# The kernel's tail: loads of x, h and top rows for the last eight chunks, the order of their final combines, and their stores to the output over two DMA queues

A Trainium2 kernel in Tile, reviewed for correctness before it was run.

## The reference

~~~python
import numpy as np
import jax
import jax.numpy as jnp
def _softmax(x, axis=-1):
    return jax.nn.softmax(x, axis=axis)
def _gelu(x):
    return jax.nn.gelu(x, approximate=True)
def _silu(x):
    return jax.nn.silu(x)
def _sigmoid(x):
    return jax.nn.sigmoid(x)
def _layernorm(x, axis=-1, eps=1e-05):
    m = jnp.mean(x, axis=axis, keepdims=True)
    v = jnp.var(x, axis=axis, keepdims=True)
    return (x - m) / jnp.sqrt(v + eps)
def _scatter_add(tgt, idx, src, axis=0):
    return tgt.at[idx].add(src)
def _segment_sum(src, seg, n):
    return jax.ops.segment_sum(src, seg, n)
kernel_name = 'mk_gnn_preln_d1_gnn_r8_3a1a56'
def setup_inputs(seed: int=0):
    np.random.seed(seed)
    _w = jnp.asarray
    def _rec_inputs():
        import jax
        import jax.numpy as jnp
        _gk = jax.random.key(seed)
        x = -0.0009044 + 1 * jax.random.normal(jax.random.fold_in(_gk, 1), (12500, 32), jnp.float32)
        src = jax.random.randint(jax.random.fold_in(_gk, 2), (400000,), 0, 12500, jnp.int32)
        dst = jax.random.randint(jax.random.fold_in(_gk, 3), (400000,), 0, 12500, jnp.int32)
        _o = jnp.argsort(dst, stable=True)
        src = src[_o]
        dst = dst[_o]
        edge_attr_32 = 0.000196303 + 1.00016 * jax.random.normal(jax.random.fold_in(_gk, 11), (400000, 32), jnp.float32)
        return (x, src, dst, edge_attr_32)
    x, src, dst, edge_attr_32 = _rec_inputs()
    def _L0_gnn_setup():
        import jax, jax.numpy as jnp
        import numpy as np
        N_NODES = 6250
        N_EDGES = 100000
        X_DIM = 32
        E_DIM = 32
        HID = 64
        OUT = 32
        key = jax.random.key(seed)
        ks = jax.random.split(key, 6)
        x = jax.random.normal(ks[0], (N_NODES, X_DIM), dtype=jnp.float32)
        edge_index = jax.random.randint(ks[1], (2, N_EDGES), 0, N_NODES, dtype=jnp.int64)
        edge_attr = jax.random.normal(ks[2], (N_EDGES, E_DIM), dtype=jnp.float32)
        in_dim = 2 * X_DIM + E_DIM
        W1 = jax.random.normal(ks[3], (in_dim, HID), dtype=jnp.float32) * (1.0 / np.sqrt(in_dim))
        b1 = jnp.zeros((HID,), dtype=jnp.float32)
        W2 = jax.random.normal(ks[4], (HID, OUT), dtype=jnp.float32) * (1.0 / np.sqrt(HID))
        b2 = jnp.zeros((OUT,), dtype=jnp.float32)
        return {'x': x, 'edge_index': edge_index, 'edge_attr': edge_attr, 'W1': W1, 'b1': b1, 'W2': W2, 'b2': b2}
    _L0_gnn_all = _L0_gnn_setup()
    _L0_gnn_in = {k: v for k, v in _L0_gnn_all.items() if k in ('W1', 'b1', 'W2', 'b2')}
    del _L0_gnn_all
    return {'x': x, 'src': src, 'dst': dst, 'edge_attr_32': edge_attr_32, 'L0_gnn_W1': _L0_gnn_in['W1'], 'L0_gnn_b1': _L0_gnn_in['b1'], 'L0_gnn_W2': _L0_gnn_in['W2'], 'L0_gnn_b2': _L0_gnn_in['b2']}
def reference(x, src, dst, edge_attr_32, L0_gnn_W1, L0_gnn_b1, L0_gnn_W2, L0_gnn_b2):
    import jax
    import jax.numpy as jnp
    def _L0_gnn_ref(x, edge_index, edge_attr, W1, b1, W2, b2):
        import jax, jax.numpy as jnp
        import numpy as np
        N_NODES = 6250
        N_EDGES = 100000
        X_DIM = 32
        E_DIM = 32
        HID = 64
        OUT = 32
        num_nodes = x.shape[0]
        rol, col = (edge_index[0], edge_index[1])
        e_feat = jnp.concatenate([x[rol], x[col], edge_attr], axis=-1)
        h = jax.nn.relu(e_feat @ W1 + b1)
        v = h @ W2 + b2
        x_cand = jax.ops.segment_max(v, col, num_segments=num_nodes)
        return jnp.maximum(x_cand, x[:, -v.shape[-1]:])
    edge_index = jnp.stack([src, dst])
    h = jnp.maximum(_layernorm(x, axis=-1), 0.0)
    x = x + _L0_gnn_ref(h, edge_index, edge_attr_32, L0_gnn_W1, L0_gnn_b1, L0_gnn_W2, L0_gnn_b2)
    return x
_drawn_inputs = setup_inputs
def setup_inputs(seed=0):
    import zlib
    import numpy as np
    out = dict(_drawn_inputs(seed))
    spreads = {'L0_gnn_b1': (0.0, 0.1), 'L0_gnn_b2': (0.0, 0.1)}
    factors = {}
    for name, (base, spread) in spreads.items():
        noise = np.random.default_rng([zlib.crc32(name.encode()), seed]).standard_normal(out[name].shape)
        drawn = base * np.exp(spread * noise) if base else spread * noise
        out[name] = jnp.asarray(drawn.astype(out[name].dtype))
    for name, factor in factors.items():
        out[name] = (out[name] * factor).astype(out[name].dtype)
    return out
~~~

## The kernel before

This version passed the check below.

Parts that the change does not touch are left out, as marked.

~~~python
from contextlib import ExitStack
import concourse.bass as bass
import concourse.tile as tile
from concourse import mybir
from concourse.masks import make_identity
from concourse._compat import with_exitstack
F32 = mybir.dt.float32
F32R = mybir.dt.float32r
F16 = mybir.dt.float16
BF16 = mybir.dt.bfloat16
I32 = mybir.dt.int32
AF = mybir.ActivationFunctionType
ALU = mybir.AluOpType
AX = mybir.AxisListType
DRAM = bass.MemoryType.DRAM
PSUM = bass.MemoryType.PSUM
SP = mybir.EngineType.SP
PE = mybir.EngineType.PE
DVE = mybir.EngineType.DVE
ACT = mybir.EngineType.Activation
POOL = mybir.EngineType.Pool
P = 128
N = 12500
E = 400000
D = 32
HID = 64
NT = 98
NP = P * NT
NS = 4
W = 32
ROWS = 24
SHIFT = 8
C = 512
J = C // P
K = C // D
HALF = K // 2
NCH = 196
S = NCH * C
SE = E // NS
TS = S // P
EP = NS * S
KEYS = 4
LOAD = 4
A1 = 7
A0 = NT // A1
MM = 4
MMC = range(2, NCH - 2)
FIFTHS = 76
MMX = [13 + 2 * (k * 90 // FIFTHS) for k in range(FIFTHS)]
RAW = 2
TILES = len(MMC) * MM
PLACES = TILES + len(MMX)
SLOTS = 112
PAD = 56
PAD_HOT = 24
PAD_ZERO = 80
SOME = 3
AHEAD = 4
BLOCK = 14
NB = NCH // BLOCK
PACK = 8
I = C // PACK
PAIRS = BLOCK // 2
FIRST = 16
LATE = NCH - 8
END = LATE - 16
PIECE = 2 * A0
GP = 3
HELD = {0: (3, 'b1'), 1: (3, 'lv'), 2: (3, 'b1 max'), 3: (3, 'b2'), 4: (3, 'b2 max'), 5: (3, 'b3'), 6: (3, 'b3 max'),
        9: (3, 'n0'), 10: (2, 'l2'), 11: (2, 'ea'), 12: (2, 'ht'), 13: (2, 'scan'), 15: (2, 'a1'), 16: (2, 'relu'),
        17: (2, 'a2'), 19: (2, 'a1 max'), 20: (2, 'a3'), 21: (2, 'tr'), 22: (2, 'b0'), 23: (2, 'a3 max')}
BANKS = 7
SOON = {(3, 0): 'a0', (3, 6): 'a2', (4, 0): 'a3', (4, 6): 'b0', (5, 0): 'b1', (5, 6): 'b2'}
ROUND = 12582912.0
LOW = 2.0 ** 100
BY_ACT = range(A1 - 3, A1)
BY_ACT_LATE = range(A1 - 5, A1)
ZERO = 392
WEIGHTS = 6 * HID + D + 2
EPS = 1e-5
# ... lines 81 to 83 left out
def gnn_kernel(ctx, tc, x, src, src_mm, src_x, src_t, dst, dst_end, dst_ext, lo, lo_c, ends_b, edge_attr, weights, w1, w2, b2, out):
    nc = tc.nc
    const = ctx.enter_context(tc.tile_pool(name="const", bufs=1))
    dram = ctx.enter_context(tc.tile_pool(name="dram", bufs=1, space=DRAM))
    gathered = ctx.enter_context(tc.tile_pool(name="gathered", bufs=14))
    h_d = dram.tile([NP, D], F32, name="h_d")
    q_d = dram.tile([NP, HID], F32, name="q_d")
    pen_d = dram.tile([EP], BF16, name="pen_d")
    top_d = dram.tile([NP, D], F32, name="top_d")
    key_d = dram.tile([(TILES + len(MMX)) * P], F16, name="key_d")
    acc_d = dram.tile([NP, D], F32, name="acc_d")
    v_d = dram.tile([P, D], F32, name="v_d")
    src_i = const.tile([P, NCH, K], I32, name="src_i")
    nc.sync.dma_start(src_i[:, :MMC.start].rearrange("p c t -> p (c t)"), src[:, :MMC.start * K])
    xs = const.tile([P, NT, D], F32, name="xs")
# ... lines 99 to 106 left out
    lo_i = const.tile([1, NCH, NS], I32, name="lo_i")
    nc.sync.dma_start(lo_i, lo_c.rearrange("(o c) s -> o c s", o=1))
    ident = const.tile([P, P], F32, name="ident")
    make_identity(nc, ident)
    counts = const.tile([P, W + A1 + A0], F32, name="counts")
# ... lines 112 to 117 left out
    below = const.tile([P, NCH // 2, 2], F32, name="below")
    key_n = const.tile([P, A1], F32, name="key_n")
    nc.gpsimd.iota(key_n, pattern=[[-1, A1]], base=0, channel_multiplier=-A1,
                   allow_small_or_imprecise_dtypes=True)
    hs = const.tile([P, 2, A1, D, A0], F32R, name="hs")
    start = const.tile([P, 2], F32, name="start")
# ... lines 124 to 126 left out
    place_k = const.tile([P, TILES + SLOTS], F32, name="place_k")[:, :PLACES]
    src_xi = const.tile([P, SLOTS], I32, name="src_xi")[:, :len(MMX)]
    nc.sync.dma_start(src_xi, src_x)
    wt = const.tile([P, WEIGHTS], F32, name="wt")
# ... lines 131 to 137 left out
    ones_p = const.tile([P, P], F32, name="ones")
    nc.vector.memset(ones_p, 1.0)
    ones = ones_p[:, :1]
    eps = const.tile([P, 1], F32, name="eps")
    nc.vector.memset(eps, EPS)
    bad = const.tile([P, NB + 5, 3], F32, name="bad")
    nc.vector.memset(bad[:, NB:], 0.0)
    general_i = const.tile([1, 1], I32, name="general_i")
    def gather(c):
        n = min(K - MM * (c in MMC), (SE - c * C) // D) - (c in MMX)
        parts = []
        for k in range(0, n, SOME):
            parts.append(gathered.tile([P, SOME, D], F32, name="gh"))
# ... lines 151 to 156 left out
    if PAD:
        const.tile([P, PAD], F32, name="pad")
    early = ctx.enter_context(tc.tile_pool(name="early", bufs=2))
    raws = []
    def raw_gather(i):
        raws.append(early.tile([P, HALF, D], F32, name="xg", bufs=3))
# ... lines 163 to 169 left out
    early_ps = ctx.enter_context(tc.tile_pool(name="early_ps", bufs=1, space=PSUM))
    ctx.enter_context(tc.manual_schedule(engines={SP, PE, DVE, ACT, POOL}))
    consts = early_ps.tile([P, C], F32, name="consts")[:, :W + A1 + A0]
# ... lines 173 to 192 left out
    def bank(name):
        return ring[0].tile([P, C], F32, name=name, tag="bank", bufs=BANKS)
# ... lines 195 to 208 left out
    def load_key_x(c):
        if c in MMX:
            small = early.tile([P, P // 2 + A0], F32, name="kx", bufs=2)
# ... lines 212 to 214 left out
    def one_hot_x(c):
        if c in MMX:
            key, mask, spaces = extras[c]
            for k in range(0, A1, 2):
                if k:
                    spaces.append(early.tile([P, HALF, D], F32R, name="xg", bufs=3).rearrange("p k d -> p (k d)"))
                else:
                    spaces.append(early.tile([P, ZERO], F32R, name="zero", bufs=1)[:, :2 * P])
# ... lines 223 to 228 left out
    def load_keys(c, queue=nc.scalar):
        if c in MMC and (c - MMC.start) % KEYS == 0:
            n = min(KEYS, MMC.stop - c)
            kb = early.tile([P, KEYS, MM * P], F16, name="kb", bufs=2)
# ... lines 233 to 236 left out
    def hot_of(c):
        if PAD_HOT and not hots:
            early.tile([P, PAD_HOT], F32, name="pad_hot", bufs=1)
        if c not in hots:
            hots[c] = early.tile([P, A1, MM * P], F32R, name="hot", bufs=2)
# ... lines 242 to 252 left out
    def one_hots_act(c):
        if c not in MMC:
            return
        for k in by_act(c):
            away = early.tile([P, MM * P], F32, name="away", bufs=2)
            nc.scalar.activation(away, keys[c], AF.Square, bias=key_n[:, k:k + 1])
            nc.scalar.activation(hot_of(c)[:, k], away, AF.Relu, bias=ones, scale=-1.0)
    def mask_of(c):
        if c in MMC:
            masks[c] = early.tile([P, MM, A0], F32, name="mask", bufs=2)
# ... lines 263 to 266 left out
    def tile(c, m):
        if c not in MMC or m == MM and c not in MMX:
            return
        if m == 0:
            mm_rows[c] = early.tile([P, MM, D], F32, name="gm", bufs=4)
# ... lines 272 to 287 left out
        one = early.tile([P, D, A0], F32, name="one", bufs=2)
# ... lines 289 to 291 left out
    def to_features(c, part):
# ... lines 293 to 295 left out
        if c not in hts:
            hts[c] = early.tile([P, K, D], F32, name="ht", bufs=4)
# ... lines 298 to 314 left out
    def load_block(b, queue=nc.scalar):
        edges = early.tile([P, 2, NS * PAIRS, PACK], I32, name="di")
        queue.dma_start(edges, dst[:, b])
        ends = early.tile([P, 2, NS * PAIRS], I32, name="ends")
# ... lines 319 to 322 left out
    def make_block(b):
        di, dn, lo_b, hi_b = loaded_b.pop(b)
        n = NS * PAIRS
        step = early.tile([P, 2, n, PACK], F32, name="step", bufs=1)
        full, step = step[:, 0], step[:, 1]
        wide = early.tile([P, 2, n], F32, name="wide", bufs=1)
        one_at, wide = wide[:, 0], wide[:, 1]
        nc.vector.tensor_tensor(full, di, lo_b[:, :, None].to_broadcast([P, n, PACK]), op=ALU.subtract)
        nc.vector.tensor_tensor(step, di, dn, op=ALU.is_gt)
        nc.vector.tensor_reduce(bad[:, b, 0:1], step, axis=AX.XY, op=ALU.max)
        nc.vector.tensor_tensor(step, di, dn, op=ALU.not_equal)
        nc.vector.scalar_tensor_tensor(full, full, 1.0, step, op0=ALU.add, op1=ALU.mult)
        nc.vector.tensor_reduce(one_at, full, axis=AX.X, op=ALU.max)
        nc.vector.tensor_reduce(wide, step, axis=AX.X, op=ALU.add)
        nc.vector.tensor_reduce(bad[:, b, 2:3], wide, axis=AX.X, op=ALU.max)
        nc.vector.tensor_tensor(wide, hi_b, lo_b, op=ALU.subtract)
        nc.vector.tensor_reduce(bad[:, b, 1:2], wide, axis=AX.X, op=ALU.max)
        at = ats[b] = early.tile([P, n, 2], F32, name="at")
        nc.vector.memset(at, 0.0)
# ... lines 342 to 344 left out
    def make_end(di, dn, lo_b):
        at = ats["end"] = early.tile([P, 2 * NS, J], F32, name="at_end", bufs=1)
        step = early.tile([P, 2, NS * PAIRS, PACK], F32, name="step", bufs=1)[:, 0].rearrange("p a b -> p (a b)")
        step = step[:, :2 * NS * J].rearrange("p (a j) -> p a j", j=J)
        nc.vector.tensor_tensor(at, di, lo_b, op=ALU.subtract)
        nc.vector.tensor_tensor(step, di, dn, op=ALU.is_gt)
        nc.vector.tensor_reduce(bad[:, NB + 2, 0:1], step, axis=AX.XY, op=ALU.max)
        nc.vector.tensor_tensor(step, di, dn, op=ALU.not_equal)
        nc.vector.scalar_tensor_tensor(at, at, 1.0, step, op0=ALU.add, op1=ALU.mult)
    raw_sq = {}
    def raw_turn(i):
        if i // 2 not in hts:
            hts[i // 2] = early.tile([P, K, D], F32, name="ht", bufs=4)
# ... lines 358 to 360 left out
    with tc.tile_pool(name="nodes", bufs=1) as pool, tc.tile_pool(name="nodes_ps", bufs=2, space=PSUM) as ps:
        sp = pool.tile([P, TILES + len(MMX)], I32, name="sp")
        nc.scalar.dma_start(sp, src_mm)
        load_block(0, nc.sync)
        if PAD_ZERO:
            early.tile([P, PAD_ZERO], F32, name="pad_zero", bufs=1)
        zero = early.tile([P, ZERO], F32, name="zero", bufs=1)
        nc.vector.memset(zero, 0.0)
        h = pool.tile([P, NT, D], F32, name="h")
        sq = pool.tile([P, NT, D], F32, name="sq")
        lo_w = pool.tile([P, NCH], I32, name="lo_w")
        nc.scalar.dma_start(lo_w, ap(lo, 0, [[NCH, NS], [0, W], [1, NCH]]))
        shares = [(pool.tile([P, 2, PIECE], F32, name=f"st{k}"), r) for k, r in enumerate(pieces)]
        def total(out, of):
            nc.vector.tensor_reduce(out, of, axis=AX.X, op=ALU.add)
        def norm_1(st, sq, h, of):
            n = of.shape[1]
            total(st[:, 0, :n], of)
            nc.vector.scalar_tensor_tensor(h, st[:, 0, :n, None].to_broadcast([P, n, D]), -1.0 / D, of,
                                           op0=ALU.mult, op1=ALU.add)
            nc.scalar.activation(sq, h, AF.Square)
        def norm_2(st, sq):
# ... lines 383 to 385 left out
        def norm_3(st, h):
            n = h.shape[1]
            nc.vector.reciprocal(st[:, 1, :n], st[:, 0, :n])
            nc.vector.scalar_tensor_tensor(h, h, 0.0, st[:, 1, :n, None].to_broadcast([P, n, D]),
                                           op0=ALU.max, op1=ALU.mult)
        raw_st = {}
        def raw_1(i):
            raw_st[i] = early.tile([P, 2, HALF], F32, name="xt", bufs=2)
            if i // 2 not in hts:
                hts[i // 2] = early.tile([P, K, D], F32, name="ht", bufs=4)
# ... lines 396 to 415 left out
        def q_transpose(i):
            fours = steps[i]
            rows = fours[0][1] * D
            hp = ps.tile([P, 4, P], F32, name="hp")
            for j, (k, n) in enumerate(fours):
                nc.tensor.transpose(hp[:n * D, j], h[:, k:k + n].rearrange("p t f -> p (t f)"), ident)
            hts_q.append(pool.tile([P, 4, P], F32, name="hq", bufs=2))
            nc.vector.tensor_copy(hts_q[i][:rows, :len(fours)], hp[:rows, :len(fours)])
        def q_multiply(i):
            fours = steps[i]
            qs = pool.tile([P, 16, HID], F32, name="qs", bufs=4)
            for j in range(0, len(fours), 2):
                two = fours[j:j + 2]
                pp = ps.tile([P, 8, HID], F32, name="pp", bufs=2)
                for m, (k, n) in enumerate(two):
                    nc.tensor.matmul(pp[:, 4 * m:4 * m + n].rearrange("p t o -> p (t o)"), hts_q[i][:n * D, j + m],
                                     wq[:n * D, :n * HID], start=True, stop=True)
# ... lines 433 to 450 left out
        key = pool.tile([P, TILES + len(MMX)], F32, name="key")
        key16 = pool.tile([P, TILES + len(MMX)], F16, name="key16")
# ... lines 453 to 455 left out
        de = pool.tile([P, EP // P + 1], I32, name="de")
# ... lines 457 to 476 left out
        pen = pool.tile([P, EP // P], BF16, name="pen")
# ... lines 478 to 483 left out
    with tc.tile_pool(name="edges", bufs=3) as pool, tc.tile_pool(name="edges_ps", bufs=1, space=PSUM) as ps:
        ring.append(ps)
        loaded = {}
        wide = {}
        windows = {}
        ofs = {}
        bases = {}
        banks = {}
        fetched = {}
        late_x = {}
        old = src_i[:, MMC.start:LATE - 4].rearrange("p c t -> p (c t)").bitcast(F32)
        late = {}
        edges = {}
        q_two = ap(q_d, 0, [[HID, NP - SHIFT], [SHIFT * HID, 2], [1, HID]])
        def load_edges(c):
            if c < NCH:
                n = min(LOAD, NCH - c) * C
                edges[c] = pool.tile([P, LOAD * C], F32, name="ea", bufs=2)
                nc.sync.dma_start(edges[c][:, :n], ea_v[:, c * C:c * C + n])
        def load_wide(t, of, c, n, queue):
            if c:
                queue.dma_start(t[:, :n], ap(of[0], of[1] + c * C, [[S, NS], [0, D], [1, n]]))
            else:
                for s in range(NS):
                    queue.dma_start(t[s * D:(s + 1) * D, :n], ap(of[0], of[1] + s * S, [[0, D], [1, n]]))
        def load(c, queue=nc.scalar):
            if c % LOAD == 0:
                n = min(LOAD, NCH - c) * C
                if c not in edges:
                    load_edges(c)
                ea = edges.pop(c)
                db = pool.tile([P, LOAD * C], I32, name="db", bufs=2)
                pb = pool.tile([P, LOAD * C + 2], BF16, name="pb", bufs=2)
                if c:
                    load_wide(db, (dst_ext, 1), c, n, queue)
                    load_wide(pb, (pen_d, 0), c, n + 2 * (c + LOAD < NCH), queue)
                wide[c] = db, pb
                for k in range(c, min(c + LOAD, NCH)):
                    loaded[k] = [t[:, (k - c) * C:(k - c + 1) * C + (t is pb)] for t in (ea, db, pb)]
            if c % 2 == 0:
                _, base = nc.values_load_multi_w_load_instructions(
                    lo_i[0:1, c:c + 2], engines=[SP], min_val=0, max_val=N,
                    skip_runtime_bounds_check_because="dst is a node, or N where the host pads")
                for k in range(2):
                    bases[c + k] = base[k * NS:(k + 1) * NS]
                fetched[c // 2] = pool.tile([P, 2, HID], F32, name="qf", bufs=3)
                for s in range(NS):
                    nc.sync.dma_start(fetched[c // 2][s * W:(s + 1) * W], q_two[bass.ds(bases[c][s], W)])
            windows[c] = bases.pop(c)
        def late_load(c, x, k):
            if c not in late_x:
                at = 2 * (NT - 64) * D + (c - LATE) // 2 * 4 * D
                late_x[c] = old[:, at:at + 4 * D].rearrange("p (i x f) -> p i x f", i=2, x=2)
            for i, t in enumerate((x_rows, h_d)[:1 + (c < NCH - 2)]):
                nc.sync.dma_start(late_x[c][k * W:(k + 1) * W, i, x, :], t[bass.ds(windows[c + x][k], W), :])
        def late_loads(c):
            for x in range(1 + (c < NCH - 2)):
                for k in range(NS):
                    late_load(c, x, k)
        def window_hots(c):
            if c < NCH - 2:
                of = ofs[c] = pool.tile([P, C], F32, name="of", bufs=2).bitcast(BF16)[:, :C]
            else:
                if c == NCH - 2:
                    last_of.append(early.tile([P, KEYS, MM * P], F16, name="kb", bufs=2))
# ... lines 549 to 553 left out
        def q_high(c):
            q = fetched.pop(c // 2)
            parts = q_parts[c // 2] = pool.tile([P, 3, 2, HID], BF16, name="qp", bufs=2)
            rest = pool.tile([P, 2, HID], F32, name="qr", bufs=2)
# ... lines 558 to 568 left out
        def lasts(c, last=None):
            if last is None:
                last = pool.tile([P, 2, NS, W], F32R, name="last", bufs=2)
# ... lines 572 to 574 left out
            return last
        def lasts_end(x, last):
            at = ats["end"].rearrange("p (s c) j -> p s c j", s=NS)[:, :, x].rearrange("p s j -> p j s")
            nc.vector.tensor_tensor(last, count_ps[:, None, None, :].to_broadcast([P, J, NS, W]),
# ... lines 579 to 581 left out
        def add_b2(m8):
            sb = pool.tile([P, C], F32, name="sb", bufs=2)[:, :P]
            nc.scalar.activation(sb, m8, AF.Identity, bias=b2c, scale=-1.0)
            return sb
        def leave_1(c, sb):
# ... lines 587 to 590 left out
            so = pool.tile([P, J, 2, P], F32R, name="so", bufs=2)[:, 0]
            nc.scalar.activation(so[:, 0], px, AF.Copy)
            return so, px
        def leave_rest(so):
            nc.vector.tensor_tensor(so[0][:, 1], so[1], so[0][:, 0].bitcast(F32), op=ALU.subtract)
        def out_of(c, pw, ins):
            passes(c // 2 + 1, "lv", ins)
            n = pw.shape[1]
            wo = pool.tile([P, 2, P], F32, name="wo", bufs=2)
            if c < NCH - 6:
                nc.scalar.activation(wo, pw[:, :, 0], AF.Copy)
            else:
                nc.vector.tensor_copy(wo[:, :n], pw[:, :, 0])
            return pw, wo
        def leave_2(c, so, last):
            pw = bank("pv").rearrange("p (x h q) -> p x h q", x=2, h=2)
            for x in range(2):
                ins = nc.tensor.matmul(pw[:, x], last[:, x].rearrange("p s w -> p (s w)"), so[0], start=True, stop=True)
            return out_of(c, pw, ins)
        def end_1(c, sm):
            n = blocks(c)
            sb = pool.tile([P, C], F32, name="sb", bufs=2)
            nc.scalar.activation(sb[:, :n * P], sm[:, :n * P], AF.Identity, bias=b2c)
            return sb
        def end_2(c, sb):
# ... lines 616 to 619 left out
            so = pool.tile([P, J, 2, P], F32R, name="so", bufs=2)
            nc.scalar.activation(so[:, :n, 0], px[:, :n], AF.Copy)
            return so, px
        def end_3(c, so):
            n = blocks(c)
            nc.vector.tensor_tensor(so[0][:, :n, 1], so[1][:, :n], so[0][:, :n, 0].bitcast(F32), op=ALU.subtract)
        def end_4(c, sos, last):
            pw = bank("pv")[:, :2 * P].rearrange("p (x h q) -> p x h q", x=1, h=2)
            for x in range(2):
                for j in range(blocks(c + x)):
                    ins = nc.tensor.matmul(pw[:, 0], last[x][:, j].rearrange("p s w -> p (s w)"), sos[x][0][:, j],
                                           start=(x == 0 and j == 0), stop=(x == 1 and j == blocks(c + 1) - 1))
            return out_of(c, pw, ins)
        def leave_3(c, pw, wo):
            n = pw.shape[1]
            nc.vector.tensor_tensor(wo[:, :n], pw[:, :, 1], wo[:, :n], op=ALU.add)
            if c >= LATE:
                late[c] = wo
                return
            for x in range(2):
                base = windows.pop(c + x)
                for k in range(NS):
                    ins = nc.sync.dma_start(top_d[bass.ds(base[k], ROWS), :], wo[k * W:k * W + ROWS, x, k * D:(k + 1) * D])
                    if c == LATE - 2:
                        apart(ins, "stripes", before.get(k))
                        before[k] = ins
                        late_load(LATE, x, k)
        before = {}
        def apart(ins, group, after=None):
            tc.declare_no_dep(ins.ins, group=group, keep=[after.ins] if after is not None else [],
                              reason="the rows of two stripes are not the same")
            tc.add_to_no_dep_group(group, ins.ins)
        def late_rows_of(c):
            wo, n = late[c], 1 + (c < NCH - 2)
            late[c] = ow = late_x[c][:, n - 1]
            for k in range(NS):
                g = slice(k * W, (k + 1) * W)
                nc.vector.tensor_tensor(ow[g, :n], wo[g, :n, k * D:(k + 1) * D], ow[g, :n], op=ALU.max if n == 2 else ALU.add)
            if n == 2:
                nc.vector.tensor_tensor(ow, ow, late_x[c][:, 0], op=ALU.add)
            else:
                nc.vector.tensor_tensor(ow[:, 0], ow[:, 0], ew, op=ALU.max)
        top_v = top_d.rearrange("(p t) f -> p t f", p=P)
        out_v = out.rearrange("(p t) f -> p t f", p=P)
        shares = {}
        def rows_of(i, r, spaces):
            shares[i] = r, [t.rearrange("p (t f) -> p t f", f=D)[:, :r.stop - r.start] for t in spaces]
            for t, of in zip(shares[i][1], (top_v, h_v)):
                nc.sync.dma_start(t, of[:, r])
        def higher(i):
            _, (t, of_h) = shares[i]
            nc.vector.tensor_tensor(t, t, of_h, op=ALU.max)
        def finish(i):
            r, (t, _) = shares.pop(i)
            nc.gpsimd.tensor_tensor(t, t, xs[:, r], op=ALU.add)
            nc.sync.dma_start(out_v[:, r], t)
        def rows_next():
            ew = pool.tile([P, D], F32, name="ew", bufs=1)
            for k in range(NS):
                nc.sync.dma_start(ew[k * W:(k + 1) * W], out[bass.ds(windows[NCH - 2][k], W), :])
            return ew
        def late_out(c):
            ow = late.pop(c)
            for x in range(1 + (c < NCH - 2)):
                for k in range(NS):
                    ins = nc.sync.dma_start(out[bass.ds(windows[c + x][k], W), :], ow[k * W:(k + 1) * W, x, :])
                    apart(ins, "late", sent.get(k))
                    nc.sync.nop()
                    sent[k] = ins
        sent = {}
        def into_ph(ph, pairs, start, stop):
            for s in range(NS):
                g = slice(s * D, (s + 1) * D)
                for x, (w, e) in enumerate(pairs):
                    ins = nc.tensor.matmul(ph[s][x * HID:(x + 1) * HID], w[g], e[g], start=start, stop=stop)
            return ins
# ... lines 696 to 699 left out
        def windows_into(c, ph):
            of = [ofs.pop(c + x) for x in range(2)]
            q = q_parts.pop(c // 2)
            for part in range(3):
                into_ph(ph, [(q[:, part, x], of[x]) for x in range(2)], False, False)
        def rows_into(c, ph):
            ht = [hts.pop(c + x).rearrange("p k e -> p (k e)") for x in range(2)]
            passes(c // 2, "ht", into_ph(ph, [(w1a, ht[x]) for x in range(2)], False, True))
        def relu(c):
            hid = []
            for k, of in enumerate(banks.pop(c)):
                if k % 2 == 0:
                    two = pool.tile([P, 2, C], F32, name="hid", bufs=2)
# ... lines 713 to 723 left out
        def scan(c, pv, before):
            pen = loaded.pop(c)[2]
            ins = nc.vector.tensor_tensor_scan(pv, pen[:, :C], pv, -LOW if before is None else before,
                                               op0=ALU.add, op1=ALU.max)
            if c % 2 == 0:
                passes(c // 2 + 1, "scan", ins)
            kept = pool.tile([P, 1], F32, name="kept", bufs=4)
            nc.vector.tensor_copy(kept, pv[:, C - 1:C])
            found = pool.tile([P, C], F32, name="sm", bufs=2)
            nc.vector.scalar_tensor_tensor(found, pen[:, 1:C + 1], LOW, pv, op0=ALU.add, op1=ALU.subtract)
            return found, kept
        def fewest(found, x, m8=None):
            if m8 is None:
                m8 = pool.tile([P, 2 * I], F32, name="m8", bufs=2)
# ... lines 738 to 740 left out
        def end_scan(c, pv, before):
            found = pool.tile([P, C], F32, name="sm", bufs=2)
            n = blocks(c) * P
            nc.vector.tensor_tensor_scan(found[:, :n], loaded.pop(c)[2][:, :n], pv[:, :n], before,
                                         op0=ALU.add, op1=ALU.max)
            return found
        for c in range(2):
# ... lines 748 to 763 left out
        for c in range(2):
            window_hots(c)
        nc.scalar.dma_start(ap(top_d, 0, [[NT * D, P], [ZERO, NT * D // ZERO], [1, ZERO]]),
                            zero[:, None, :].to_broadcast([P, NT * D // ZERO, ZERO]))
        tile(3, 0)
# ... lines 769 to 788 left out
        for c in range(0, NCH - 4, 2):
# ... lines 790 to 811 left out
            b_next = (c + 3 * AHEAD) // BLOCK
            if c % LOAD and b_next < NB and b_next not in ats and b_next not in loaded_b:
                load_block(b_next)
            if c == LATE + 2:
                ea = pool.tile([P, LOAD * C], F32, name="ea", bufs=2)
                rows_of(1, slice(32, 64), [ea[:, :LOAD * C // 2], ea[:, LOAD * C // 2:]])
                for k in range(c, NCH, 2):
                    late_loads(k)
            if c:
                tile(a, 1)
# ... lines 822 to 824 left out
                tile(a, 3)
                so = leave_1(c - 2, sb)
                to_features(a, 3)
                to_features(a, J)
                leave_rest(so)
                q_mid(*q_next)
                q_low(*q_next)
                one_hots_act(a + 2)
                if c == LATE + 2:
                    for k in range(a, NCH):
                        window_hots(k)
# ... lines 836 to 838 left out
                to_features(b, 0)
            else:
                tile(b, 3)
                tile(a + 2, 0)
# ... lines 843 to 846 left out
            last_next = lasts(c)
            if c == LATE + 2:
                pv = second_layer(c, hid)
                halves = scans(c, pv, kept)
# ... lines 851 to 853 left out
            if c:
                one_hots(a + 2, 0, 2)
                tile(b, 1)
                pw = leave_2(c - 2, so, last)
            to_features(b, 1)
            last = last_next
# ... lines 860 to 864 left out
            if c:
                leave_3(c - 2, *pw)
            if c == LATE + 2:
                so = leave_1(c, sb)
                leave_rest(so)
                higher(0)
            if c == 2 * AHEAD:
                places(FIRST, len(MMC))
                places_x()
            if (c + 4) % BLOCK == 0 and (c + 4) // BLOCK < NB:
                make_block((c + 4) // BLOCK)
            if c == END:
                end_in = early.tile([P, 3, 2 * NS, J], I32, name="di_end", bufs=1)
# ... lines 878 to 885 left out
            if c == LATE:
                db = pool.tile([P, LOAD * C], I32, name="db", bufs=2).bitcast(F32)
# ... lines 888 to 893 left out
            to_features(b, 3)
            to_features(b, J)
            if c == LATE + 2:
                higher(1)
                higher(2)
            if a + 2 < NCH - 2:
                if c:
                    tile(a + 2, 0)
            else:
                ph = edges_into(c + 2)
                windows_into(c + 2, ph)
# ... lines 905 to 910 left out
            if c == (NB - 1) * BLOCK:
                nc.vector.tensor_scalar(bad[:, :NB, 1], bad[:, :NB, 1], float(ROWS), None, op0=ALU.is_ge)
                nc.vector.tensor_scalar(bad[:, :NB, 2], bad[:, :NB, 2], 1.0, None, op0=ALU.is_gt)
                own = lo_i.rearrange("p (c x) s -> p c x s", x=2)
                half = NCH // 4
                for k in range(2):
                    r = slice(k * half, (k + 1) * half)
                    gap = early.tile([P, 2, NS * PAIRS, PACK], F32, name="step", bufs=1)[:, 0].rearrange("p a b -> p (a b)")
                    gap = gap[0:1, :half * NS].rearrange("p (c s) -> p c s", s=NS)
                    nc.vector.tensor_tensor(gap, own[:, r, 1], own[:, r, 0], op=ALU.subtract)
                    nc.vector.tensor_scalar(gap, gap, float(SHIFT), None, op0=ALU.is_lt)
                    nc.vector.tensor_reduce(bad[0:1, NB + 3, k:k + 1], gap, axis=AX.XY, op=ALU.max)
                    n = half - k
                    nc.vector.tensor_tensor(gap[:, :n], own[:, r.start + 1:r.start + 1 + n, 0], own[:, r.start:r.start + n, 0],
                                            op=ALU.subtract)
                    nc.vector.tensor_scalar(gap[:, :n], gap[:, :n], float(SHIFT + W - 1), None, op0=ALU.is_gt)
                    nc.vector.tensor_reduce(bad[0:1, NB + 4, k:k + 1], gap[:, :n], axis=AX.XY, op=ALU.max)
                near = bad[0:1, NB:NB + 2].rearrange("p a b -> p (a b)")
                for k, of in enumerate(((NCH - 3, 0), (NCH - 2, LATE))):
                    nc.vector.tensor_tensor(near[:, k * (NS - 1):(k + 1) * (NS - 1)], lo_i[:, of[0], :NS - 1],
                                            lo_i[:, of[1], 1:], op=ALU.subtract)
                nc.vector.tensor_scalar(near, near, float(-W), None, op0=ALU.is_gt)
                worst = pool.tile([P, 1], F32, name="worst", bufs=1)
                nc.vector.tensor_reduce(worst, bad, axis=AX.XY, op=ALU.max)
        for ins, at in waiting:
            if at not in passed:
                continue
            tc.add_manual_dep(ins.ins, passed[at].ins.name,
                              mybir.DependencyInfo(mybir.DependencyClass.Sync, mybir.DependencyReason.DATA))
        c = NCH - 4
        nc.gpsimd.drain()
        for k in range(3):
            finish(k)
        ew = rows_next()
        rows_into(c, ph)
        hid = relu(c)
        for k in range(c + 2, NCH):
            for part in range(J + 1):
                to_features(k, part)
        pw = leave_2(c - 2, so, last)
        late_rows_of(c - 4)
        late_out(c - 4)
        pv = second_layer(c, hid)
        ph = edges_into(c + 2)
        windows_into(c + 2, ph)
# ... lines 956 to 961 left out
        pv = second_layer(c + 2, hid)
        so = leave_1(c, sb)
        lasts_2 = early.tile([P, A1, MM * P], F32R, name="hot", bufs=2).rearrange("p k e -> p (k e)")
        lasts_2 = lasts_2[:, :4 * C].rearrange("p (x j s w) -> p x j s w", x=4, j=J, s=NS)
        lasts_2 = [lasts_2[:, x] for x in range(4)]
        lasts_2[0] = lasts(c, lasts_2[0][:, :2])
        for x in range(2):
            lasts_end(x, lasts_2[2 + x])
        leave_rest(so)
        leave_3(c - 2, *pw)
        late_rows_of(c - 2)
        late_out(c - 2)
        pw = leave_2(c, so, lasts_2[0])
        sms = [end_scan(c + 2, pv[0], kept)]
        sms.append(end_scan(c + 3, pv[1], sms[0][:, C - 1:C]))
        sbs = [end_1(c + 2 + x, sms[x]) for x in range(2)]
        leave_3(c, *pw)
        late_rows_of(c)
        late_out(c)
        so = [end_2(c + 2 + x, sbs[x]) for x in range(2)]
        for x in range(2):
            end_3(c + 2 + x, so[x])
        leave_3(c + 2, *end_4(c + 2, so, lasts_2[2:]))
        late_rows_of(c + 2)
        late_out(c + 2)
        flag = nc.values_load(general_i[0:1, 0:1], min_val=0, max_val=P)
    with tc.tile_pool(name="out", bufs=1) as pool:
        acc = pool.tile([P, NT, D], F32, name="acc")
        part = pool.tile([P, NT, D], F32, name="part")
        with tc.If(flag > 0):
            with tc.tile_pool(name="general", bufs=1) as gp, tc.tile_pool(name="general_ps", bufs=1, space=PSUM) as ps:
# ... lines 993 to 995 left out
                lower = gp.tile([P, P], F32, name="lower")
# ... lines 997 to 999 left out
                w1f = gp.tile([3 * D, HID], F32, name="w1f")
                nc.sync.dma_start(w1f, w1)
                w2f = gp.tile([HID + 1, D], F32, name="w2f")
                nc.sync.dma_start(w2f[:HID], w2)
                nc.sync.dma_start(w2f[HID:], b2[None, :])
                hid = gp.tile([HID + 1, P], F32, name="hid1")
# ... lines 1006 to 1008 left out
                with tc.For_i(0, TS, 1) as i:
                    for s in range(NS):
                        d_ap = dst_t[s, bass.ds(i, 1), :]
                        dc = gp.tile([P, 1], I32, name="dc")
                        dr = gp.tile([P, P], I32, name="dr")
                        sc = gp.tile([P, 1], I32, name="sc")
                        nc.sync.dma_start(dc, d_ap.rearrange("o p -> p o"))
                        nc.sync.dma_start(dr, d_ap.to_broadcast([P, P]))
                        nc.sync.dma_start(sc, src_t[s, bass.ds(i, 1), :].rearrange("o p -> p o"))
                        xg = gp.tile([P, 2 * D], F32, name="xg")
                        for k, idx in ((0, sc), (1, dc)):
                            nc.gpsimd.indirect_dma_start(
                                out=xg[:, k * D:(k + 1) * D], out_offset=None, in_=h_d[:, :],
                                in_offset=bass.IndirectOffsetOnAxis(ap=idx[:, :1], axis=0))
                        xt = gp.tile([3 * D, P], F32, name="xt")
                        nc.sync.dma_start(xt[2 * D:], ea_t[s, bass.ds(i, 1)].rearrange("o f p -> (o f) p"))
                        pg = ps.tile([2 * D, P], F32, name="pg")
                        nc.tensor.transpose(pg, xg, ident)
                        nc.vector.tensor_copy(xt[:2 * D], pg)
                        p1 = ps.tile([HID, P], F32, name="p1")
                        nc.tensor.matmul(p1, w1f, xt, start=True, stop=True)
                        nc.scalar.activation(hid[:HID], p1, AF.Relu, bias=b1c[:HID])
                        p2 = ps.tile([P, D], F32, name="p2")
                        nc.tensor.matmul(p2, hid, w2f, start=True, stop=True)
                        ve = gp.tile([P, D], F32, name="ve")
                        nc.vector.tensor_copy(ve, p2)
                        nc.sync.dma_start(v_d, ve)
                        sb = gp.tile([P, P, D], F32, name="sb")
                        nc.sync.dma_start(sb, v_d[None, :, :].to_broadcast([P, P, D]))
                        dcf = gp.tile([P, 1], F32, name="dcf")
                        nc.vector.tensor_copy(dcf, dc)
                        eq = gp.tile([P, P], F32, name="eq")
                        nc.vector.tensor_scalar(eq, dr, dcf, None, op0=ALU.is_equal)
                        nc.vector.tensor_tensor(sb, sb, eq[:, :, None].to_broadcast([P, P, D]), op=ALU.mult)
                        top = gp.tile([P, D], F32, name="top")
                        nc.vector.tensor_reduce(top, sb.rearrange("p j f -> p f j"), axis=AX.X, op=ALU.max)
                        nc.vector.tensor_tensor(eq, eq, lower, op=ALU.mult)
                        rep = gp.tile([P, 1], F32, name="rep")
                        nc.vector.tensor_reduce(rep, eq, axis=AX.X, op=ALU.max)
                        nc.vector.scalar_tensor_tensor(rep, rep, float(NP), dcf, op0=ALU.mult, op1=ALU.add)
                        to = gp.tile([P, 1], I32, name="to")
                        nc.vector.tensor_copy(to, rep)
                        old = gp.tile([P, D], F32, name="old")
                        nc.gpsimd.indirect_dma_start(
                            out=old, out_offset=None, in_=acc_d[:, :],
                            in_offset=bass.IndirectOffsetOnAxis(ap=dc[:, :1], axis=0))
                        nc.vector.tensor_tensor(top, top, old, op=ALU.max)
                        nc.gpsimd.indirect_dma_start(
                            out=acc_d[:, :], out_offset=bass.IndirectOffsetOnAxis(ap=to[:, :1], axis=0),
                            in_=top, in_offset=None, bounds_check=NP - 1, oob_is_err=False)
                nc.sync.dma_start(acc.rearrange("p t f -> p (t f)"), acc_v)
                nc.scalar.dma_start(part, h_v)
                nc.vector.tensor_tensor(acc, acc, part, op=ALU.max)
                nc.vector.tensor_tensor(acc, acc, xs, op=ALU.add)
                nc.sync.dma_start(out_v, acc)
def kernel(x, src, dst, edge_attr_32, L0_gnn_W1, L0_gnn_b1, L0_gnn_W2, L0_gnn_b2):
# ... lines 1065 to 1123 left out
    args = [
        nc.dram_tensor(f"in_{name}", a.shape, mybir.dt.from_np(a.dtype), kind="ExternalInput").ap()
        for name, a in arrays.items()
    ]
    args.append(nc.dram_tensor("out_0", (NP, D), F32, kind="ExternalOutput").ap())
# ... lines 1129 to 1133 left out
~~~

## The change

The change shortens the end of the kernel. The rows of x and h that the chunk pairs 188 and 190 need are fetched earlier. The last window takes its neighbour's rows from `top_d` in place of a read back of `out`, so no pair waits for the bulk stores before its arithmetic. The final combines move behind the scans and layers on the critical path, and their stores to `out` are split by stripe between the sync and scalar queues, with the window bases loaded into registers of both engines.

~~~diff
--- before.py
+++ after.py
@@ -521,9 +521,9 @@
                 for k in range(c, min(c + LOAD, NCH)):
                     loaded[k] = [t[:, (k - c) * C:(k - c + 1) * C + (t is pb)] for t in (ea, db, pb)]
             if c % 2 == 0:
                 _, base = nc.values_load_multi_w_load_instructions(
-                    lo_i[0:1, c:c + 2], engines=[SP], min_val=0, max_val=N,
+                    lo_i[0:1, c:c + 2], engines=[SP, ACT][:1 + (c >= LATE)], min_val=0, max_val=N,
                     skip_runtime_bounds_check_because="dst is a node, or N where the host pads")
                 for k in range(2):
                     bases[c + k] = base[k * NS:(k + 1) * NS]
                 fetched[c // 2] = pool.tile([P, 2, HID], F32, name="qf", bufs=3)
@@ -533,10 +533,12 @@
         def late_load(c, x, k):
             if c not in late_x:
                 at = 2 * (NT - 64) * D + (c - LATE) // 2 * 4 * D
                 late_x[c] = old[:, at:at + 4 * D].rearrange("p (i x f) -> p i x f", i=2, x=2)
-            for i, t in enumerate((x_rows, h_d)[:1 + (c < NCH - 2)]):
+            for i, t in enumerate((x_rows, h_d)):
                 nc.sync.dma_start(late_x[c][k * W:(k + 1) * W, i, x, :], t[bass.ds(windows[c + x][k], W), :])
+            if c == NCH - 2:
+                nc.sync.dma_start(late_x[c][k * W:(k + 1) * W, 1, 1, :], top_d[bass.ds(windows[c][k], W), :])
         def late_loads(c):
             for x in range(1 + (c < NCH - 2)):
                 for k in range(NS):
                     late_load(c, x, k)
@@ -596,9 +598,9 @@
         def out_of(c, pw, ins):
             passes(c // 2 + 1, "lv", ins)
             n = pw.shape[1]
             wo = pool.tile([P, 2, P], F32, name="wo", bufs=2)
-            if c < NCH - 6:
+            if c < NCH - 4:
                 nc.scalar.activation(wo, pw[:, :, 0], AF.Copy)
             else:
                 nc.vector.tensor_copy(wo[:, :n], pw[:, :, 0])
             return pw, wo
@@ -642,24 +644,24 @@
                     ins = nc.sync.dma_start(top_d[bass.ds(base[k], ROWS), :], wo[k * W:k * W + ROWS, x, k * D:(k + 1) * D])
                     if c == LATE - 2:
                         apart(ins, "stripes", before.get(k))
                         before[k] = ins
-                        late_load(LATE, x, k)
+                        nc.sync.nop()
         before = {}
         def apart(ins, group, after=None):
             tc.declare_no_dep(ins.ins, group=group, keep=[after.ins] if after is not None else [],
                               reason="the rows of two stripes are not the same")
             tc.add_to_no_dep_group(group, ins.ins)
         def late_rows_of(c):
             wo, n = late[c], 1 + (c < NCH - 2)
-            late[c] = ow = late_x[c][:, n - 1]
+            late[c] = ow = late_x[c][:, 1]
             for k in range(NS):
                 g = slice(k * W, (k + 1) * W)
-                nc.vector.tensor_tensor(ow[g, :n], wo[g, :n, k * D:(k + 1) * D], ow[g, :n], op=ALU.max if n == 2 else ALU.add)
-            if n == 2:
-                nc.vector.tensor_tensor(ow, ow, late_x[c][:, 0], op=ALU.add)
-            else:
-                nc.vector.tensor_tensor(ow[:, 0], ow[:, 0], ew, op=ALU.max)
+                nc.vector.tensor_tensor(ow[g, :n], wo[g, :n, k * D:(k + 1) * D], ow[g, :n], op=ALU.max)
+            nc.vector.tensor_tensor(ow[:, :n], ow[:, :n], late_x[c][:, 0, :n], op=ALU.add)
+        def higher_next():
+            ow = late_x[NCH - 2][:, 1]
+            nc.vector.tensor_tensor(ow[:, 0], ow[:, 0], ow[:, 1], op=ALU.max)
         top_v = top_d.rearrange("(p t) f -> p t f", p=P)
         out_v = out.rearrange("(p t) f -> p t f", p=P)
         shares = {}
         def rows_of(i, r, spaces):
@@ -672,20 +674,15 @@
         def finish(i):
             r, (t, _) = shares.pop(i)
             nc.gpsimd.tensor_tensor(t, t, xs[:, r], op=ALU.add)
             nc.sync.dma_start(out_v[:, r], t)
-        def rows_next():
-            ew = pool.tile([P, D], F32, name="ew", bufs=1)
-            for k in range(NS):
-                nc.sync.dma_start(ew[k * W:(k + 1) * W], out[bass.ds(windows[NCH - 2][k], W), :])
-            return ew
-        def late_out(c):
-            ow = late.pop(c)
+        def late_out(c, queue):
+            ow = late[c]
             for x in range(1 + (c < NCH - 2)):
-                for k in range(NS):
-                    ins = nc.sync.dma_start(out[bass.ds(windows[c + x][k], W), :], ow[k * W:(k + 1) * W, x, :])
+                for k in range(queue is nc.scalar, NS, 2):
+                    ins = queue.dma_start(out[bass.ds(windows[c + x][k], W), :], ow[k * W:(k + 1) * W, x, :])
                     apart(ins, "late", sent.get(k))
-                    nc.sync.nop()
+                    queue.nop()
                     sent[k] = ins
         sent = {}
         def into_ph(ph, pairs, start, stop):
             for s in range(NS):
@@ -811,12 +808,15 @@
                 load(k)
             b_next = (c + 3 * AHEAD) // BLOCK
             if c % LOAD and b_next < NB and b_next not in ats and b_next not in loaded_b:
                 load_block(b_next)
+            if c == LATE:
+                for k in range(2):
+                    late_loads(c + 2 * k)
             if c == LATE + 2:
                 ea = pool.tile([P, LOAD * C], F32, name="ea", bufs=2)
                 rows_of(1, slice(32, 64), [ea[:, :LOAD * C // 2], ea[:, LOAD * C // 2:]])
-                for k in range(c, NCH, 2):
+                for k in range(c + 2, NCH, 2):
                     late_loads(k)
             if c:
                 tile(a, 1)
                 to_features(a, 1)
@@ -866,9 +866,8 @@
                 leave_3(c - 2, *pw)
             if c == LATE + 2:
                 so = leave_1(c, sb)
                 leave_rest(so)
-                higher(0)
             if c == 2 * AHEAD:
                 places(FIRST, len(MMC))
                 places_x()
             if (c + 4) % BLOCK == 0 and (c + 4) // BLOCK < NB:
@@ -893,10 +892,10 @@
             tile(b, MM)
             to_features(b, 3)
             to_features(b, J)
             if c == LATE + 2:
-                higher(1)
-                higher(2)
+                for k in range(3):
+                    higher(k)
             if a + 2 < NCH - 2:
                 if c:
                     tile(a + 2, 0)
             else:
@@ -940,17 +939,15 @@
         c = NCH - 4
         nc.gpsimd.drain()
         for k in range(3):
             finish(k)
-        ew = rows_next()
         rows_into(c, ph)
         hid = relu(c)
         for k in range(c + 2, NCH):
             for part in range(J + 1):
                 to_features(k, part)
         pw = leave_2(c - 2, so, last)
-        late_rows_of(c - 4)
-        late_out(c - 4)
+        leave_3(c - 2, *pw)
         pv = second_layer(c, hid)
         ph = edges_into(c + 2)
         windows_into(c + 2, ph)
         rows_into(c + 2, ph)
@@ -964,27 +961,32 @@
         lasts_2 = early.tile([P, A1, MM * P], F32R, name="hot", bufs=2).rearrange("p k e -> p (k e)")
         lasts_2 = lasts_2[:, :4 * C].rearrange("p (x j s w) -> p x j s w", x=4, j=J, s=NS)
         lasts_2 = [lasts_2[:, x] for x in range(4)]
         lasts_2[0] = lasts(c, lasts_2[0][:, :2])
-        for x in range(2):
-            lasts_end(x, lasts_2[2 + x])
         leave_rest(so)
-        leave_3(c - 2, *pw)
-        late_rows_of(c - 2)
-        late_out(c - 2)
         pw = leave_2(c, so, lasts_2[0])
         sms = [end_scan(c + 2, pv[0], kept)]
         sms.append(end_scan(c + 3, pv[1], sms[0][:, C - 1:C]))
         sbs = [end_1(c + 2 + x, sms[x]) for x in range(2)]
+        for x in range(2):
+            lasts_end(x, lasts_2[2 + x])
+        higher_next()
         leave_3(c, *pw)
-        late_rows_of(c)
-        late_out(c)
         so = [end_2(c + 2 + x, sbs[x]) for x in range(2)]
+        late_rows_of(c - 4)
+        late_out(c - 4, nc.sync)
         for x in range(2):
             end_3(c + 2 + x, so[x])
-        leave_3(c + 2, *end_4(c + 2, so, lasts_2[2:]))
+        late_rows_of(c - 2)
+        late_out(c - 2, nc.sync)
+        pw = end_4(c + 2, so, lasts_2[2:])
+        late_rows_of(c)
+        late_out(c, nc.sync)
+        leave_3(c + 2, *pw)
         late_rows_of(c + 2)
-        late_out(c + 2)
+        late_out(c + 2, nc.sync)
+        for k in range(4):
+            late_out(c - 4 + 2 * k, nc.scalar)
         flag = nc.values_load(general_i[0:1, 0:1], min_val=0, max_val=P)
     with tc.tile_pool(name="out", bufs=1) as pool:
         acc = pool.tile([P, NT, D], F32, name="acc")
         part = pool.tile([P, NT, D], F32, name="part")
~~~

## The check

The check is the build for the chip, then a run in the instruction-level simulator with its race detector on. The run must end, and the outputs must be finite and agree with the reference within bounds. The ways it can end:

A. it passes
B. a data race: two accesses to the same memory (SBUF, PSUM or DRAM) that nothing orders, a PSUM bank conflict among them
C. a semaphore race: a wait that different increments can meet, or an increment or clear that is not ordered with a wait and can change what the wait sees
D. deadlock or hang: instructions wait on each other for ever, whether the build finds the cycle, the simulator stops, or the run times out
E. NaN or inf turns up in an output or on the way
F. wrong values: finite, but they differ from the reference by more than the check allows
G. a read of memory that was never written or still holds another tile's data, or an access out of bounds
H. the build refuses the kernel: no space, an operand or instruction that the hardware rules do not allow, or a check of the builder such as low-precision accumulation
I. the chip stops the program with an error

## The review, before the run

**`wo`, least trusted.** `out_of` allocates `wo = pool.tile([P, 2, P], F32, name="wo", bufs=2)`, and the change leaves the two slots as they are. For `c >= LATE` (188), `leave_3` stores nothing and keeps the tile with `late[c] = wo`. Its last reader is then `late_rows_of(c)`, on the Vector engine.

Live tiles in the old order:
- `leave_2(188)` runs in trip 190 and `leave_2(190)` runs after the loop, so two are live.
- `late_rows_of(188)` follows at once, and `late_rows_of(190)` comes before `leave_2(192)`.
- There are never more than two.

Live tiles in the new order, with `c = 192` after the loop:
- Trip 190: `leave_2(188)` takes one slot, and `leave_3(188)` keeps the tile.
- `pw = leave_2(c - 2, so, last)` takes the other slot for 190, and `leave_3(c - 2, *pw)` keeps that tile too.
- `pw = leave_2(c, so, lasts_2[0])` needs a third slot for 192. No `late_rows_of` has run yet.
- `late_rows_of(c - 4)`, the last reader of 188, stands after `leave_3(c, *pw)` and the two `end_2` calls.

For `c = 192` the test `c < NCH - 4` is false, so the first write of the third tile is `nc.vector.tensor_copy(wo[:, :n], pw[:, :, 0])`. `manual_schedule` names DVE, so that engine runs in the written order. The copy waits for the slot of 188 or 190, and both are released only by Vector instructions behind it in the same queue. That is a closed cycle. The left-out lines cannot contain an earlier `late_rows_of(188)`: they are unchanged, and the old text made that call itself.

**Other tiles at the tail.** `so` and the `pv` bank keep their order or are freed sooner. `leave_3(190)` now evacuates its bank right after `leave_2(190)`.

**`late_x`.** The four areas start at element 2·34·32 = 2176 of `old` and take 128 each, so they end at 2688 of 2912. They cover index columns of chunks 138 to 169, whose gathers are long past by trip 188. For 194, positions `[0,0]`, `[1,0]` and `[1,1]` hold x, h and top, and all three are written before use. `[0,1]` is never read.

**Windows.** Trip 190 already used windows up to 194 at this place, so by the same lead trip 188 should have those up to 191. The `[SP, ACT]` register load covers chunks 188 to 195. That is 32 values on ACT, as many late values as SP held before.

**`top_d`.** The read for 194 is issued in trip 190, after the stores of 186 in trip 188. Later pairs do not write `top_d`. The reader is not in the "stripes" group, so its dependence on the stores stays.

**Numerics.** For 194, `higher_next` and `late_rows_of` give x + max(h, top, wo). The old form was max(out, x + wo), which is the same result. Shapes agree: `ow[:, :n]` against `late_x[c][:, 0, :n]`.

**`out`.** Even stripes go on sync and odd stripes on scalar, so each stripe's stores stay on one queue, chained by `sent[k]`. The first scalar store has no predecessor in `sent`. It must keep its own dependence on the `finish` stores. If the group declaration loses that edge, it is a race. This is a second doubt, but the slot cycle is met earlier, during the build.

**Bounds.** A base is at most 12500, and 12500 + 32 stays below the 12544 rows.

Chances: A 6%, B 5%, C 1%, D 83%, E 0.5%, F 1.5%, G 1%, H 1.5%, I 0.5%.

Forecast: D.

## The result

The version deadlocked.

~~~text
DeadlockException: Deadlock detected!
Tile wo_41647 (needed by I-41648, InstTensorCopy from kernel.py::605) is waiting for a slot of tag 'wo' (without tag= or offset=, a tile's tag is its name) of pool 'edges' (bufs=2); all of that tag's slots are held by wo_41354, wo_41548.
If the tiles on a line above must be live at the same time, raise bufs= for their tag or give some of them another tag.
  line 1131, in kernel: with tile.TileContext(nc) as tc:
~~~

## The repair

A later version passed the same check. Against the failing version:

~~~diff
--- before.py
+++ after.py
@@ -592,19 +592,19 @@
             passes(c // 2 + 1, "tr", ins)
             so = pool.tile([P, J, 2, P], F32R, name="so", bufs=2)[:, 0]
             nc.scalar.activation(so[:, 0], px, AF.Copy)
             return so, px
         def leave_rest(so):
             nc.vector.tensor_tensor(so[0][:, 1], so[1], so[0][:, 0].bitcast(F32), op=ALU.subtract)
         def out_of(c, pw, ins):
             passes(c // 2 + 1, "lv", ins)
             n = pw.shape[1]
-            wo = pool.tile([P, 2, P], F32, name="wo", bufs=2)
+            wo = pool.tile([P, 2, P], F32, name="wo", bufs=3)
             if c < NCH - 4:
                 nc.scalar.activation(wo, pw[:, :, 0], AF.Copy)
             else:
                 nc.vector.tensor_copy(wo[:, :n], pw[:, :, 0])
             return pw, wo
         def leave_2(c, so, last):
             pw = bank("pv").rearrange("p (x h q) -> p x h q", x=2, h=2)
             for x in range(2):
                 ins = nc.tensor.matmul(pw[:, x], last[:, x].rearrange("p s w -> p (s w)"), so[0], start=True, stop=True)
@@ -639,19 +639,19 @@
                 late[c] = wo
                 return
             for x in range(2):
                 base = windows.pop(c + x)
                 for k in range(NS):
                     ins = nc.sync.dma_start(top_d[bass.ds(base[k], ROWS), :], wo[k * W:k * W + ROWS, x, k * D:(k + 1) * D])
                     if c == LATE - 2:
                         apart(ins, "stripes", before.get(k))
                         before[k] = ins
-                        nc.sync.nop()
+                        late_load(LATE + 4, x, k)
         before = {}
         def apart(ins, group, after=None):
             tc.declare_no_dep(ins.ins, group=group, keep=[after.ins] if after is not None else [],
                               reason="the rows of two stripes are not the same")
             tc.add_to_no_dep_group(group, ins.ins)
         def late_rows_of(c):
             wo, n = late[c], 1 + (c < NCH - 2)
             late[c] = ow = late_x[c][:, 1]
             for k in range(NS):
@@ -809,20 +809,19 @@
             b_next = (c + 3 * AHEAD) // BLOCK
             if c % LOAD and b_next < NB and b_next not in ats and b_next not in loaded_b:
                 load_block(b_next)
             if c == LATE:
                 for k in range(2):
                     late_loads(c + 2 * k)
             if c == LATE + 2:
                 ea = pool.tile([P, LOAD * C], F32, name="ea", bufs=2)
                 rows_of(1, slice(32, 64), [ea[:, :LOAD * C // 2], ea[:, LOAD * C // 2:]])
-                for k in range(c + 2, NCH, 2):
-                    late_loads(k)
+                late_loads(NCH - 2)
             if c:
                 tile(a, 1)
                 to_features(a, 1)
                 tile(a, 2)
                 to_features(a, 2)
                 tile(a, 3)
                 so = leave_1(c - 2, sb)
                 to_features(a, 3)
                 to_features(a, J)
~~~

## Which parts matter

Each of these was run through the same check:

- only the part of the repair at lines 601 to 601 (from `wo = pool.tile([P, 2, P], F32, name="wo", bufs=2)`) of the failing version: failed with a data race ("RaceCondition: Single-core race (core 0) / WRITE(top_d_66) without proper synchronization with prior op WRITE(top_d_66) that updates DMAHW6_49 to 3024, but this WRITE only waited on DMAHW6_49 >= 3008. Both are SDMA packets (numbered per (queue, engine) ring, over the whole run, in the order their producers registered them): prior is packets on HWDGE queue of SP (qSPDynamicHW) engines 0,1,2,3,4,5,6,7,8,9,10,11 (#1245 on engine 0); current is packets on HWDGE queue of SP (qSPDynamicHW) engines 0,1,2,3,4,5,6,7,8,9,10,11 (#1249 on engine 0): the two DMAs spr")
- only the part of the repair at lines 648 to 648 (from `nc.sync.nop()`) of the failing version: deadlocked, as before
- the repair without its part at lines 601 to 601 (from `wo = pool.tile([P, 2, P], F32, name="wo", bufs=2)`) of the failing version: deadlocked, as before
- the repair without its part at lines 818 to 819 (from `for k in range(c + 2, NCH, 2):`) of the failing version: passed the check

## Why

**The fault.** `out_of` takes its tile from a tag with two slots: `wo = pool.tile([P, 2, P], F32, name="wo", bufs=2)`. From `LATE` (188) on, `leave_3` stores nothing and keeps the tile with `late[c] = wo`. The last reader is then `late_rows_of`, on the Vector engine. `late_out` reads `ow`, which lies in `late_x`, so it does not hold `wo`.

The change moved the readers behind a third writer. Code order in the failing version, with c = 192 after the loop:

1. Trip 190: `leave_2(c - 2, so, last)` writes the tile of 188, and `leave_3` keeps it.
2. After the loop: `pw = leave_2(c - 2, so, last)` writes the tile of 190, and `leave_3(c - 2, *pw)` keeps it.
3. `pw = leave_2(c, so, lasts_2[0])` needs a tile for 192. This is the waiter.
4. `late_rows_of(c - 4)`, the last read of 188, comes later. It stands behind `leave_3(c, *pw)` and the `end_2` calls.
5. `late_rows_of(c - 2)`, the last read of 190, comes later still.

For 192 the test `c < NCH - 4` is false. The first write is therefore `nc.vector.tensor_copy(wo[:, :n], pw[:, :, 0])`, line 605, the `InstTensorCopy from kernel.py::605` of the message. Only 192 and 194 take that branch, and 192 comes first. By this count the two holders are the tiles of 188 and 190.

`manual_schedule` lists DVE, so the Vector engine keeps the written order. The copy of step 3 waits for slots that only steps 4 and 5, behind it on the same engine, can free. Before the change `late_rows_of(c - 4)` and `late_rows_of(c - 2)` both preceded `leave_2(c, ...)`, so two slots sufficed.

**The repair.** `bufs=3` at line 601 removes the deadlock and is a true cure: the tiles of 188, 190 and 192 each have a slot. The tile of 194, written in `end_4`, can take the slot of 188, because `late_rows_of(c - 4)` stands before it. The runs agree: the repair without this line deadlocks as before, and with this line alone the deadlock is gone.

**A second fault behind the first.** With line 601 alone the check fails with a race between two writes of `top_d` on the SP queue. The later write waited for 3008, while the earlier one brings the semaphore to 3024. So behind the deadlock the failing version also had an order that the race detector rejects; the build stopped before the detector could run.

Putting `late_load(LATE + 4, x, k)` in place of `nc.sync.nop()` between the stripe stores removes the report. The version before the change also had loads there. Line 648 alone still deadlocks. The two parts together pass, which is the run without lines 818 to 819.

The message names twelve engines, which fits stores of `ROWS` = 24 rows. Packets #1245 and #1249 are four apart, which fits the x = 0 and x = 1 stores of one stripe with no loads between them. That pairing is an inference.

**Not needed.** Narrowing the loop to `late_loads(NCH - 2)` drops a second load of the same rows for 192; the check passes without it.

**Not settled.** Nothing shown explains why the wait stops one DMA short although, if the pairing above is right, `keep=[after.ins]` appears to ask for that order. Nor is it shown whether the loads cure that order or only change what the detector sees. The scalar-queue stores to `out` passed with the repair.

## On a chip

The build stops, so nothing of the deadlock reaches a chip; the same order written by hand with semaphores would hang, since a Vector instruction would wait for later ones of its own in-order queue (from the code's order and the Trainium skill's page "PSUM — Partial Sum Buffer", which calls the Vector queue strict FIFO). The `top_d` race behind it could do real harm if the two stores share rows: the Trainium skill's page "DMA: Bandwidth & Descriptors" says that a place on the same queue does not order the landing of two writes; not run on a chip.

## The review in hindsight

The review named the fault and the letter. The step that decided it was counting live `wo` tiles in both orders: "`pw = leave_2(c, so, lasts_2[0])` needs a third slot for 192. No `late_rows_of` has run yet." It then took the right engine for the first write from `c < NCH - 4`, and used `manual_schedule` to show that the releasing reads could not overtake the copy. It also closed off the left-out lines with a sound argument: they are unchanged, and the old text made the call itself.

There is one real gap. On `top_d` it checked only the read for 194 against the stores: "The reader is not in the "stripes" group, so its dependence on the stores stays." It did not examine the pair of stores, although the diff swaps `late_load(LATE, x, k)` for `nc.sync.nop()` exactly between them, inside a group whose dependences are declared away except for `keep=`. The run with `bufs=3` alone then failed on two writes of `top_d`. The review's second doubt went to the stores to `out`, which passed with the repair. The visible code does not reveal the short wait, but the edited spot between hand-relaxed stores deserved a line.

## What to carry to other kernels

When a change moves the last reader of a tile later, count the tiles of its tag that are live at each new first write, and compare with `bufs`. On an engine whose order is fixed by hand, a write that waits for a slot freed only by a later instruction of the same engine is a deadlock. A build that stops at one fault can hide another: here the extra slot exposed a race of two DMA writes. So look again at every place where a change alters what is issued between DMAs whose dependences were declared away.
